# Low-half extraction for the first weight chunk moved from VectorE to TensorE and ScalarE, with the semaphores split to match

A Trainium2 kernel in raw Bass, reviewed for correctness before it was run.

## The reference

~~~python
import numpy as np
import jax
import jax.numpy as jnp
def _softmax(x, axis=-1):
    return jax.nn.softmax(x, axis=axis)
def _gelu(x):
    return jax.nn.gelu(x, approximate=True)
def _silu(x):
    return jax.nn.silu(x)
def _sigmoid(x):
    return jax.nn.sigmoid(x)
def _layernorm(x, axis=-1, eps=1e-05):
    m = jnp.mean(x, axis=axis, keepdims=True)
    v = jnp.var(x, axis=axis, keepdims=True)
    return (x - m) / jnp.sqrt(v + eps)
def _scatter_add(tgt, idx, src, axis=0):
    return tgt.at[idx].add(src)
def _segment_sum(src, seg, n):
    return jax.ops.segment_sum(src, seg, n)
kernel_name = 'mk_cond_seq_d1_seqx_r2_18eb6f'
def setup_inputs(seed: int=0):
    np.random.seed(seed)
    _w = jnp.asarray
    def _rec_inputs():
        import jax
        import jax.numpy as jnp
        _rk = jax.random.key(seed)
        x = -0.0003929 + 0.9999 * jax.random.normal(jax.random.fold_in(_rk, 1), (8, 512, 512), jnp.float32)
        _lenS = 512 - jax.random.randint(jax.random.fold_in(_rk, 7), (8,), 0, max(1, 512 // 4) + 1, jnp.int32)
        _lenS2 = 512 - jax.random.randint(jax.random.fold_in(_rk, 8), (8,), 0, max(1, 512 // 4) + 1, jnp.int32)
        cond_256 = -0.0209273 + 1.04763 * jax.random.normal(jax.random.fold_in(_rk, 11), (8, 128), jnp.float32)
        return (x, cond_256)
    x, cond_256 = _rec_inputs()
    def _L0_cond_setup():
        import jax, jax.numpy as jnp
        import numpy as np
        EPS = 1e-06
        def act_quant(x):
            scale = 127.0 / jnp.clip(jnp.max(jnp.abs(x), axis=-1, keepdims=True), 1e-05, None)
            return jnp.clip(jnp.round(x * scale), -128.0, 127.0) / scale
        def weight_quant(w):
            scale = 1.0 / jnp.clip(jnp.mean(jnp.abs(w)), 1e-05, None)
            return jnp.clip(jnp.round(w * scale), -1.0, 1.0) / scale
        key = jax.random.key(seed)
        k0, k1, k2, k3, k4 = jax.random.split(key, 5)
        B, S, D, FF, C = (4, 2048, 512, 2048, 128)
        return {'x': jax.random.normal(k0, (B, S, D), jnp.float32), 'cond': jax.random.normal(k1, (B, C), jnp.float32), 'norm_w': jax.random.normal(k2, (D, C), jnp.float32) * 0.02, 'up_w': jax.random.normal(k3, (2 * FF, D), jnp.float32) * 0.02, 'down_w': jax.random.normal(k4, (D, FF), jnp.float32) * 0.02}
    _L0_cond_all = _L0_cond_setup()
    _L0_cond_in = {k: v for k, v in _L0_cond_all.items() if k in ('norm_w', 'up_w', 'down_w')}
    del _L0_cond_all
    return {'x': x, 'cond_256': cond_256, 'L0_cond_norm_w': _L0_cond_in['norm_w'], 'L0_cond_up_w': _L0_cond_in['up_w'], 'L0_cond_down_w': _L0_cond_in['down_w']}
def reference(x, cond_256, L0_cond_norm_w, L0_cond_up_w, L0_cond_down_w):
    import jax
    import jax.numpy as jnp
    def _L0_cond_ref(x, cond, norm_w, up_w, down_w):
        import jax, jax.numpy as jnp
        import numpy as np
        EPS = 1e-06
        def act_quant(x):
            scale = 127.0 / jnp.clip(jnp.max(jnp.abs(x), axis=-1, keepdims=True), 1e-05, None)
            return jnp.clip(jnp.round(x * scale), -128.0, 127.0) / scale
        def weight_quant(w):
            scale = 1.0 / jnp.clip(jnp.mean(jnp.abs(w)), 1e-05, None)
            return jnp.clip(jnp.round(w * scale), -1.0, 1.0) / scale
        scale = cond @ norm_w.T + 1.0
        ms = jnp.mean(x * x, axis=-1, keepdims=True)
        h = x * (scale[:, None, :] * jax.lax.rsqrt(ms + EPS))
        u = h @ up_w.T
        val, gate = jnp.split(u, 2, axis=-1)
        h = val * jax.nn.gelu(gate, approximate=False)
        hq = h + jax.lax.stop_gradient(act_quant(h) - h)
        wq = down_w + jax.lax.stop_gradient(weight_quant(down_w) - down_w)
        y = hq @ wq.T
        return y + x
    x = _L0_cond_ref(x, cond_256, L0_cond_norm_w, L0_cond_up_w, L0_cond_down_w)
    return x
_drawn_inputs = setup_inputs
def setup_inputs(seed=0):
    import zlib
    import numpy as np
    out = dict(_drawn_inputs(seed))
    spreads = {}
    factors = {}
    for name, (base, spread) in spreads.items():
        noise = np.random.default_rng([zlib.crc32(name.encode()), seed]).standard_normal(out[name].shape)
        drawn = base * np.exp(spread * noise) if base else spread * noise
        out[name] = jnp.asarray(drawn.astype(out[name].dtype))
    for name, factor in factors.items():
        out[name] = (out[name] * factor).astype(out[name].dtype)
    return out
~~~

## The kernel before

This version passed the check below.

Parts that the change does not touch are left out, as marked.

~~~python
import concourse.bass as bass
from concourse import mybir
from contextlib import ExitStack
def gated_ffn_program(nc, x, cond, norm_w, up_w, down_w, out):
    F32, F16, I32 = mybir.dt.float32, mybir.dt.float16, mybir.dt.int32
    ALU, ACT, AX = mybir.AluOpType, mybir.ActivationFunctionType, mybir.AxisListType
    P = nc.NUM_PARTITIONS
    B, T, D = x.shape
    C = cond.shape[1]
    FF = down_w.shape[1]
    KT = D // P
    TT = T // P
    FT = FF // P
    VG = 2
    VC = 3
    LAST = B - 1
    BEFORE = LAST - 1
    H = T // 2
    KP = KT // 2
    MAGIC = 1.5 * 2.0 ** 23
    EXPONENT = 0x7F800000
    TINY = 2.0 ** -100
    W_GAIN = 2.0 ** 10
    H_GAIN = 2.0 ** 6
    RMS_EPS = 1e-6
    QMAX, QMIN, QEPS = 127.0, -128.0, 1e-5
    NA, NB = 7, 7
# ... lines 28 to 31 left out
    W_CHUNKS = [(0, 2), (2, 2), (4, 2), (6, 1)]
    NC = len(W_CHUNKS)
    CHUNK_OF = {A11: 0, S1: 0, S2: 1, S4: 1, A12: 2, S3: 2, A22: 3}
    MIX = 6
    X_CUTS = [(0, 3), (3, 4)]
    K_ORDER = [0, 2, 1, 3]
    KEPT = 4
    RING = 4
    LOADS = (FT - KEPT) // RING
    EARLY = 2
    PAIRS = FT // 2
    PAIR_ORDER = [(EARLY // 2 + i) % PAIRS for i in range(PAIRS)]
    QUANT_FROM = 2
    MAX_GROUPS = [(0, 2), (2, 4), (6, 3), (9, 3), (12, 3), (15, 1)]
    MAX_OPS = 2 * len(MAX_GROUPS) - 1
    MAX_AFTER = {s + n - 1: j for j, (s, n) in enumerate(MAX_GROUPS)}
    DOWN_AFTER = {10: 0, 12: 1, 13: 2, 14: 3}
    STAGED_AT = {0: 0, 1: 1, 3: 2, 5: 3}
    BY_TILE_FROM = 6
    WSTAGE = 3
    SQUARES_AT = {2: (0, 1), 3: (2, 3)}
    RMS_AT, REFINE_AT, NORMALISE_AT = 4, 5, 5
    XT_AT = {6: 0, 7: 1, 8: 2, 11: 3}
    XF_AT = {6: 0, 7: 1, 10: 2, 11: 3}
    XMIX_AT = {8: 0, 12: 1}
    XHI_AT = {8: 0, 9: 1, 12: 2, 13: 3}
    XLO_AT = {9: 0, 10: 1, 13: 2, 14: 3}
    PIECES = 2 * KT
    PC = FF // 2
    DW_SUM = {2 * i: i for i in range(PIECES)}
    DW_CLIP = {1 + i: i for i in range(PIECES)}
    DW_TERN = {2 + i: i for i in range(PIECES)}
# ... lines 64 to 67 left out
    SLOT = 2 * NA * KP * P
    scratch = nc.dram_tensor("w_scratch", (FT - KEPT, P, SLOT), F16, kind="Internal").ap()
    ctx = ExitStack()
    with ctx:
        def sb(name, shape, dt):
            return ctx.enter_context(nc.sbuf_tensor(name, shape, dt))
        def pb(name):
            return ctx.enter_context(nc.psum_tensor(name, [P, 512], F32))
        def sem(name):
            return ctx.enter_context(nc.semaphore(name))
        def at_least(engine, signal, n):
            if not isinstance(n, int) or n > 0:
                engine.wait_ge(signal, n)
        wslots = sb("wslots", [P, KEPT + RING, SLOT], F16)
        dT = sb("dT", [P, FT, D], F16)
        h = sb("h", [P, (FT + EARLY) * T], F32)
        q = sb("q", [P, FT * T], F16)
        xT = sb("xT", [P, 2 * 2 * KP * NB * H], F16)
        xin = sb("xin", [P, TT, D], F32)
        wst = sb("wst", [P, WSTAGE, VG, D], F32)
        dwb = sb("dwb", [P, 2, PC], F32)
        snapPU = sb("snapPU", [P, 2, T], F32)
        snapC = sb("snapC", [P, 2, T], F32)
        g = sb("g", [P, 2, T], F32)
        m = sb("m", [P, T], F32)
        mpart = sb("mpart", [P, T], F32)
        xf1 = sb("xf", [P, NB * H], F32)
        ident = sb("ident", [P, P], F32)
        ident16 = sb("ident16", [P, P], F16)
        ones = sb("ones", [P, P], F32)
        c_w = sb("c_w", [P, FT * VG], F32)
        inv_w = sb("inv_w", [P, FT * VG], F32)
        c_all = sb("c_all", [P, B * FT * VC], F32)
        c_b = sb("c_b", [P, B], F32)
        inv_b = sb("inv_b", [P, B], F32)
        scl = sb("scl", [P, KT * B], F32)
        bmax = sb("bmax", [P, B], F32)
        brow = sb("brow", [B, 1], F32)
        ss, ms, neg_half, r_pow, r_a, r_b, rstd, amax, amax_inv, qscale, dq = [
            sb(n, [P, TT], F32) for n in
            "ss ms neg_half r_pow r_a r_b rstd amax amax_inv qscale dq".split()]
        dq_end = sb("dq_end", [P, TT], F32)
        dwsum = sb("dwsum", [P, PIECES], F32)
        dwmean, sw, mdq = [sb(n, [P, 1], F32) for n in ("dwmean", "sw", "mdq")]
        xres = wst[:, 0, :, :]
        ystage = wst[:, 1, :, :]
        tern = wst[:, 2, :, :].rearrange("p v d -> p (v d)").bitcast(F16).rearrange("p (a f) -> p a f", a=2)
        squared = xf1[:, 0:TT * D // 2].bitcast(F16).rearrange("p (t d) -> p t d", d=D)
        q32 = q[:, :].bitcast(F32)
        kept = wslots[:, 0:KEPT, :].rearrange("p s n -> p (s n)")
# ... lines 118 to 139 left out
        def slot_of(s):
            return s if s < KEPT else KEPT + (s - KEPT) % RING
        def w_part(s, part, blk, n):
            return wslots[:, slot_of(s), (part * NA + blk) * KP * P:(part * NA + blk + n) * KP * P]
        def w_tile(s, part, blk, kp):
            at = ((part * NA + blk) * KP + kp) * P
            return wslots[:, slot_of(s), at:at + P]
        def wf(s):
            return q32[:, s % 2 * NA * KP * P:(s % 2 + 1) * NA * KP * P].rearrange("p (a n) -> p a n", a=NA)
        def x_part(b, part, kp, blk, n):
            at = b % 2 * (2 * KP * NB * H) + ((part * KP + kp) * NB + blk) * H
            return xT[:, bass.ds(at, n * H)]
# ... lines 152 to 166 left out
        BA = [pb("A0"), pb("A1")]
        BB = [pb("B0"), pb("B1")]
        X = pb("X")
        S = pb("S")
        Y = [pb("Y0"), pb("Y1")]
        WB = [S, Y[0], Y[1]]
        LASTY = [BA[0], BA[1], BB[0], BB[1]]
# ... lines 174 to 192 left out
        xn_ready = sem("xn_ready")
        xT_psum = sem("xT_psum")
        xf_ready = sem("xf_ready")
        xmix_steps = sem("xmix_steps")
        xhi_ready = sem("xhi_ready")
        xlo_ready = sem("xlo_ready")
        w_loaded = [sem(f"w_loaded{i}") for i in range(WSTAGE)]
        w_steps = sem("w_steps")
        w_scale_ready = sem("w_scale_ready")
        mix_steps = sem("mix_steps")
        wT_psum = sem("wT_psum")
        whi_ready = sem("whi_ready")
        wlo_ready = sem("wlo_ready")
        w_stored = sem("w_stored")
        w_in = [sem(f"w_in{i}") for i in range(RING)]
        c_ready = sem("c_ready")
        dw_loaded = [sem(f"dw_loaded{i}") for i in range(2)]
        dw_sums = sem("dw_sums")
        dw_total_psum = sem("dw_total_psum")
        dw_steps = sem("dw_steps")
        dw_scale_ready = sem("dw_scale_ready")
        dw_added = sem("dw_added")
        dw_clipped = sem("dw_clipped")
        dw_rounded = sem("dw_rounded")
        dT_psum = sem("dT_psum")
# ... lines 218 to 247 left out
        y_done = sem("y_done")
        xres_loaded = [sem(f"xres_loaded{i}") for i in range(2)]
        ystage_free = [sem(f"ystage_free{i}") for i in range(2)]
        tail_stored = sem("tail_stored")
        block = ctx.enter_context(nc.Block())
        @block.sync
        def _(sp):
            def load_w(p):
                if p >= WSTAGE:
                    sp.wait_ge(mix_steps, MIX * (p - WSTAGE) + 2)
                sp.dma_start(wst[:, p % WSTAGE], up_v[p]).then_inc(w_loaded[p % WSTAGE], 16)
            def store_slot(s):
                sp.wait_ge(wlo_ready, NC * (s + 1))
                sp.dma_start(scratch[s - KEPT], wslots[:, slot_of(s), :]).then_inc(w_stored, 16)
            def load_slot(b, s):
                sp.wait_ge(gate_psum, FT * b + (s - RING + 1 if s >= KEPT + RING else s - RING + 1 - KEPT))
                sp.dma_start(wslots[:, slot_of(s), :], scratch[s - KEPT]).then_inc(w_in[(s - KEPT) % RING], 16)
            def load_dw(i, n):
                k, a = divmod(i, 2)
                if n >= 2 and n < PIECES + 2:
                    sp.wait_ge(dw_sums, n - 1)
                elif n >= PIECES + 2:
                    sp.wait_ge(dw_rounded, n - PIECES - 1)
                sp.dma_start(dwb[:, i % 2, :], dw_v[k, a]).then_inc(dw_loaded[i % 2], 16)
            def load_x(b):
                sp.dma_start(xin[:, :, :], x_block(x_v, b)).then_inc(x_loaded, 16)
            def load_xres(b, t):
                sp.dma_start(xres[:, t % 2, :], x_tile(x_v, b, t)).then_inc(xres_loaded[t % 2], 16)
            def store_y(b, t):
                sp.wait_ge(y_done, TT * b + (t + 1))
                sp.dma_start(x_tile(out_v, b, t), ystage[:, t % 2, :]).then_inc(ystage_free[t % 2], 16)
            def batch(b, first=False, final=False):
                load_slot(b, 7)
                if not final:
                    sp.wait_ge(xT_psum, KT * b + KT)
                    load_x(b + 1)
                if first:
# ... lines 285 to 311 left out
                store_y(b - 1, 3)
            sp.dma_start(nw, norm_w.rearrange("(k p) c -> p k c", p=P)).then_inc(norm_w_loaded, 16)
            load_w(0)
            for t in range(TT):
                sp.dma_start(xin[:, t, :], x_tile(x_v, 0, t)).then_inc(x0_loaded[t], 16)
            for p in range(1, WSTAGE):
                load_w(p)
            sp.wait_ge(xT_psum, KT)
            load_x(1)
            load_dw(0, 0)
            load_dw(1, 1)
            for s in range(FT):
# ... lines 324 to 327 left out
                if s >= KEPT:
                    store_slot(s)
            sp.wait_ge(w_stored, 16 * (FT - KEPT))
            for s in range(4, 7):
                load_slot(1, s)
# ... lines 333 to 337 left out
            batch(LAST, final=True)
            sp.wait_ge(xT_psum, KT * B)
            load_x(LAST)
            for t in range(TT):
# ... lines 342 to 344 left out
            for t in range(TT):
                sp.wait_ge(y_done, TT * LAST + t + 1)
                sp.dma_start(out_v[LAST, :, t, :], ytail[:, t, :]).then_inc(tail_stored, 16)
            for i in range(2):
                sp.wait_ge(ystage_free[i], 16 + 16 * LAST * TT // 2)
            sp.wait_ge(tail_stored, 16 * TT)
        @block.gpsimd
        def _(pool):
            pool.memset(ident[:, :], 0.0).then_inc(ident_steps, 1)
            pool.memset(ones[:, :], 1.0)
            pool.memset(neg_half[:, :], -0.5)
            pool.wait_ge(ident_steps, 1)
            pool.affine_select(out=ident[:, :], in_=ident[:, :], compare_op=ALU.not_equal, fill=1.0,
                               base=0, pattern=[[-1, P]], channel_multiplier=1).then_inc(ident_steps, 1)
            pool.wait_ge(ident_steps, 2)
            pool.tensor_copy(ident16[:, :], ident[:, :]).then_inc(consts_ready, 1)
            def rsqrt(b):
                pool.wait_ge(ms_ready, b + 1)
                pool.tensor_tensor(r_pow[:, :], ms[:, :], neg_half[:, :], ALU.pow).then_inc(pow_ready, 1)
            def w_mix(p):
                f = wf(p)
                done = MIX * p
                pool.wait_ge(w_scale_ready, p + 1)
                if p >= 2:
                    pool.wait_ge(wT_psum, NC * (p - 1))
                pool.tensor_scalar(f[:, A21:A22 + 1, :].rearrange("p a n -> p (a n)"), wst[:, p % WSTAGE, 1, :],
                                   inv_w[:, VG * p + 1:VG * p + 2], 1.0, ALU.mult, ALU.mult).then_inc(mix_steps, 1)
                pool.tensor_scalar(f[:, A11:A12 + 1:A12 - A11, :],
                                   wst[:, p % WSTAGE, 0, :].rearrange("p (a n) -> p a n", a=2),
                                   inv_w[:, VG * p:VG * p + 1], 1.0, ALU.mult, ALU.mult).then_inc(mix_steps, 1)
                pool.wait_ge(mix_steps, done + 1)
                pool.tensor_tensor(f[:, S1, :], f[:, A21, :], f[:, A22, :], ALU.add).then_inc(mix_steps, 1)
# ... lines 377 to 398 left out
            def down_clip(i):
# ... lines 400 to 404 left out
                pool.tensor_scalar(dwb[:, i % 2, :], dwb[:, i % 2, :], MAGIC + 1.0, MAGIC - 1.0, ALU.min, ALU.max)\
                    .then_inc(dw_clipped, 1)
            def batch(b, first=False, final=False):
                for s in range(FT):
                    gate_second(b if s else b - 1, (s - 1) % FT)
# ... lines 410 to 434 left out
        def _(act):
# ... lines 436 to 448 left out
            def x_out(b, j, bank=X):
                k = K_ORDER[j]
                act.wait_ge(xT_psum, KT * b + (j + 1))
                if not is_first(b):
                    act.wait_ge(xlo_ready, 4 * b + (2 if j >= 2 else 0))
                act.activation(xf_of(b, k % KP)[:, k // KP * T:(k // KP + 1) * T], bank[:, :], ACT.Copy,
                               scale=scl_of(b, k)).then_inc(xf_ready, 1)
            def x_high(b, kp, cut):
                blk, n = X_CUTS[cut]
                act.wait_ge(xmix_steps, 8 * b + (4 * kp + (4 if cut else 2)))
                act.activation(x_part(b, 0, kp, blk, n), xf_of(b, kp)[:, blk * H:(blk + n) * H], ACT.Copy)\
                    .then_inc(xhi_ready, 1)
            def w_high(p, c):
                blk, n = W_CHUNKS[c]
                at = NC * p + c
                act.wait_ge(wT_psum, at + 1)
                if p >= KEPT + RING and c == 0:
                    act.wait_ge(w_stored, 16 * (p - KEPT - RING + 1))
                    act.wait_ge(gate_psum, p - RING + 1)
                act.activation(w_part(p, 0, blk, n), WB[at % 3][:, 0:n * KP * P], ACT.Copy).then_inc(whi_ready, 1)
            def snap_u3(b, s):
                act.wait_ge(u3_psum, FT * b + (s + 1))
                act.activation(snapC[:, s % 2, 0:H], BA[s % 2][:, 0:H], ACT.Copy).then_inc(u3_snap, 1)
            def snap_p1(b, s):
                act.wait_ge(p1_psum, FT * b + (s + 1))
                at_least(act, val_ready, FT * b + (s - 1))
                act.activation(snapPU[:, s % 2, 0:H], BA[s % 2][:, 0:H], ACT.Copy).then_inc(p1_snap, 1)
            def snap_p5(b, s):
                act.wait_ge(p5_psum, FT * b + (s + 1))
                act.activation(snapC[:, s % 2, H:T], BB[s % 2][:, H:T], ACT.Copy).then_inc(p5_snap, 1)
            def snap_u2(b, s):
                act.wait_ge(u2_psum, FT * b + (s + 1))
                act.activation(snapPU[:, s % 2, H:T], BA[s % 2][:, 0:H], ACT.Copy).then_inc(u2_snap, 1)
            def gelu_first(b, s):
                act.wait_ge(gate_psum, FT * b + (s + 1))
# ... lines 484 to 490 left out
            def add_magic(i):
                pair = h_tiles(LAST, 2 * PAIR_ORDER[i], 2)
                act.wait_ge(qe_clipped, i + 1)
                act.activation(pair, pair, ACT.Copy, bias=MAGIC).then_inc(qe_magic, 1)
            def q_round(i):
                act.wait_ge(qe_magic, (i + 1) // 2)
                act.activation(q_of(LAST, i), h_tiles(LAST, 2 * PAIR_ORDER[i], 2), ACT.Copy, bias=-MAGIC)\
                    .then_inc(qe_ready_act, 1)
            def x_ahead(b, s):
# ... lines 500 to 503 left out
                if s in XHI_AT:
                    x_high(b, *divmod(XHI_AT[s], 2))
            def batch(b, first=False, final=False):
                for s in range(FT):
                    of, before = (b, s - 1) if s else (b - 1, FT - 1)
                    snap_u3(of, before)
                    snap_p1(b, s)
                    snap_p5(b, s)
                    gelu_first(of, before)
                    snap_u2(b, s)
                    gelu_second(of, before)
                    if not final:
                        x_ahead(b + 1, s)
                    if first and s in DW_TERN:
                        i = DW_TERN[s]
                        act.wait_ge(dT_psum, i + 1)
                        act.activation(*dw_out(i), ACT.Copy).then_inc(dT_ready, 1)
            squares(0)
            for c in range(3):
                w_high(0, c)
            act.wait_ge(scl_ready, 1)
            for j in range(KT):
                x_out(0, j, X0[j])
            for cut in range(2):
                for kp in range(KP):
                    x_high(0, kp, cut)
            w_high(0, 3)
            for s in range(FT):
                if s > 0:
                    snap_u3(0, s - 1)
                snap_p1(0, s)
                snap_p5(0, s)
                if s + 1 < FT:
                    w_high(s + 1, 0)
                if s > 0:
                    act.wait_ge(c_ready, s)
                    gelu_first(0, s - 1)
                snap_u2(0, s)
                if s + 1 < FT:
                    w_high(s + 1, 1)
                if s > 0:
                    gelu_second(0, s - 1)
                if s + 1 < FT:
                    w_high(s + 1, 2)
                x_ahead(1, s)
                if s in DW_SUM:
                    i = DW_SUM[s]
                    act.wait_ge(dw_loaded[i % 2], 16 * (i // 2 + 1))
                    act.activation(dwb[:, i % 2, :], dwb[:, i % 2, :], ACT.Abs, accum_out=dwsum[:, i:i + 1])\
                        .then_inc(dw_sums, 1)
                if s + 1 < FT:
                    w_high(s + 1, 3)
            act.wait_ge(c_ready, FT + VC)
            batch(1, first=True)
            with act.Fori(2, LAST) as b:
                batch(b)
            batch(LAST, final=True)
            snap_u3(LAST, FT - 1)
            gelu_first(LAST, FT - 1)
# ... lines 563 to 567 left out
        def _(dve):
            def rms(b):
                dve.wait_ge(squares_ready, b + 1)
                dve.tensor_scalar(ms[:, :], ss[:, :], 1.0 / D, RMS_EPS, ALU.mult, ALU.add).then_inc(ms_ready, 1)
            def refine(b):
                dve.wait_ge(pow_ready, b + 1)
                dve.tensor_tensor(r_a[:, :], r_pow[:, :], r_pow[:, :], ALU.mult).then_inc(newton_steps, 1)
                dve.wait_ge(newton_steps, 3 * b + 1)
                dve.tensor_tensor(r_b[:, :], r_a[:, :], ms[:, :], ALU.mult).then_inc(newton_steps, 1)
                dve.wait_ge(newton_steps, 3 * b + 2)
                dve.tensor_scalar(r_a[:, :], r_b[:, :], -0.5, 1.5, ALU.mult, ALU.add).then_inc(newton_steps, 1)
                dve.wait_ge(newton_steps, 3 * b + 3)
                dve.tensor_tensor(rstd[:, :], r_pow[:, :], r_a[:, :], ALU.mult).then_inc(rstd_ready, 1)
            def normalise(b):
                dve.wait_ge(rstd_ready, b + 1)
                for t in range(TT):
                    dve.tensor_scalar(xin[:, t, :], xin[:, t, :], rstd[:, t:t + 1], None, ALU.mult).then_inc(xn_ready, 1)
            def x_mix_first(kp):
                f = xf_of(0, kp).rearrange("p (a t) -> p a t", a=NB)
# ... lines 587 to 593 left out
            def x_low(b, kp, cut, nth):
                blk, n = X_CUTS[cut]
                dve.wait_ge(xhi_ready, 4 * b + nth)
                dve.tensor_tensor(x_part(b, 1, kp, blk, n), xf_of(b, kp)[:, blk * H:(blk + n) * H],
                                  x_part(b, 0, kp, blk, n), ALU.subtract).then_inc(xlo_ready, 1)
            def w_scale(p):
                pair = slice(VG * p, VG * p + VG)
                dve.wait_ge(w_loaded[p % WSTAGE], 16 * (p // WSTAGE + 1))
                dve.tensor_reduce(inv_w[:, pair], wst[:, p % WSTAGE, :, :], AX.X, ALU.max,
                                  apply_absolute_value=True).then_inc(w_steps, 1)
                dve.wait_ge(w_steps, 3 * p + 1)
                dve.tensor_scalar(c_w[:, pair], inv_w[:, pair], TINY, 1.0 / W_GAIN, ALU.max, ALU.mult)\
# ... lines 606 to 610 left out
                dve.reciprocal(inv_w[:, pair], c_w[:, pair]).then_inc(w_scale_ready, 1)
            def w_low(p, c):
                blk, n = W_CHUNKS[c]
                at = NC * p + c
                dve.wait_ge(whi_ready, at + 1)
                dve.tensor_tensor(w_part(p, 1, blk, n), WB[at % 3][:, 0:n * KP * P], w_part(p, 0, blk, n), ALU.subtract)\
                    .then_inc(wlo_ready, 1)
            def c_first(p):
                pair = slice(VG * p, VG * p + VG)
# ... lines 620 to 626 left out
            def hidden(b, s):
# ... lines 628 to 630 left out
                dve.scalar_tensor_tensor(out=h_tile(b, s), in0=h_tile(b, s), scalar=c_of(b, s, 0), in1=g[:, s % 2, :],
                                         op0=ALU.mult, op1=ALU.mult).then_inc(h_ready, 1)
            def largest(b, s):
                if s not in MAX_AFTER:
# ... lines 635 to 642 left out
                dve.tensor_reduce(into[:, :], h_tiles(b, first, n).rearrange("p n t -> p t n"), AX.X, ALU.max,
                                  apply_absolute_value=True).then_inc(max_ready, 1)
                if j > 0:
                    dve.wait_ge(max_ready, MAX_OPS * b + 2 * j)
                    dve.tensor_tensor(m[:, :], m[:, :], mpart[:, :], ALU.max).then_inc(max_ready, 1)
            def quant_scale(b):
# ... lines 649 to 655 left out
                dve.wait_ge(amax_steps, 3 * b + 3)
                dve.tensor_scalar(qscale[:, :], amax_inv[:, :], QMAX, None, ALU.mult).then_inc(qscale_ready, 1)
                dve.tensor_scalar(dq_of(b)[:, :], amax[:, :], mdq[:, 0:1], None, ALU.mult).then_inc(dq_ready, 1)
            def q_scale(b, i):
                pair = h_tiles(b, 2 * PAIR_ORDER[i], 2)
# ... lines 661 to 678 left out
            def y_out(b, t, bank, res, stage):
                dve.wait_ge(dq_ready, b + 1)
                dve.wait_ge(y_psum, TT * b + (t + 1))
                dve.scalar_tensor_tensor(out=stage, in0=bank[:, :], scalar=dq_of(b)[:, t:t + 1], in1=res,
                                         op0=ALU.mult, op1=ALU.add).then_inc(y_done, 1)
            def staged_out(b, t):
                use = 32 * b + 16 * (t // 2 + 1)
# ... lines 686 to 688 left out
            def down_mean():
# ... lines 690 to 695 left out
                dve.reciprocal(sw[:, :], dwmean[:, :]).then_inc(dw_scale_ready, 1)
                dve.tensor_scalar(mdq[:, :], dwmean[:, :], 1.0 / QMAX, None, ALU.mult).then_inc(dw_steps, 1)
            def down_round(i):
                dve.wait_ge(dw_clipped, i + 1)
                at_least(dve, dT_psum, i - 1)
                dve.tensor_scalar(tern[:, i % 2, :], dwb[:, i % 2, :], MAGIC, None, ALU.subtract).then_inc(dw_rounded, 1)
            def batch(b, first=False, final=False):
                for s in range(FT):
                    if first and s == 0:
# ... lines 705 to 738 left out
            dve.tensor_reduce(bmax[:, :], scl[:, :].rearrange("p (k b) -> p b k", b=B), AX.X, ALU.max,
                              apply_absolute_value=True).then_inc(scl_steps, 1)
            dve.wait_ge(bmaxT_psum, 1)
            dve.tensor_reduce(brow[:, :], BA[1][0:B, 0:P], AX.X, ALU.max).then_inc(scl_steps, 1)
            rms(0)
            dve.wait_ge(bmax_psum, 1)
            dve.tensor_scalar(c_b[:, :], BA[0][:, 0:B], TINY, 1.0 / H_GAIN, ALU.max, ALU.mult).then_inc(scl_steps, 1)
            dve.wait_ge(scl_steps, 4)
            dve.tensor_scalar(c_b[:, :].bitcast(I32), c_b[:, :].bitcast(I32), EXPONENT, None, ALU.bitwise_and)\
               .then_inc(scl_steps, 1)
            dve.wait_ge(scl_steps, 5)
            dve.reciprocal(inv_b[:, :], c_b[:, :]).then_inc(scl_steps, 1)
            dve.wait_ge(scl_steps, 6)
            dve.tensor_tensor(scl[:, :].rearrange("p (k b) -> p k b", b=B), scl[:, :].rearrange("p (k b) -> p k b", b=B),
                              inv_b[:, :].unsqueeze(1).to_broadcast([P, KT, B]), ALU.mult).then_inc(scl_ready, 1)
            refine(0)
            normalise(0)
            w_scale(1)
            for c in range(3):
                w_low(0, c)
            dve.wait_ge(scl_ready, 1)
            c_first(0)
            for kp in range(KP):
                x_mix_first(kp)
            for cut in range(2):
                for kp in range(KP):
                    x_low(0, kp, cut, KP * cut + kp + 1)
            w_low(0, 3)
            w_scale(2)
            for s in range(FT):
                if s > 0:
                    value(0, s - 1)
                    if s + 2 < FT:
                        w_scale(s + 2)
                if s == RMS_AT:
                    rms(1)
                if s == REFINE_AT:
                    refine(1)
                    normalise(1)
                if s in XLO_AT:
                    x_low(1, *divmod(XLO_AT[s], 2), XLO_AT[s] + 1)
                if s + 1 < FT:
                    w_low(s + 1, 0)
                    c_first(s + 1)
                    w_low(s + 1, 1)
                if s > 0:
                    hidden(0, s - 1)
                    largest(0, s - 1)
                if s + 1 < FT:
                    w_low(s + 1, 2)
                    w_low(s + 1, 3)
            value(0, FT - 1)
            c_rest = c_all[:, FT * VC:B * FT * VC].rearrange("p (b n v) -> p b n v", b=LAST, v=VC)
            for v, of in enumerate((0, 1, 1)):
                dve.tensor_tensor(c_rest[:, :, :, v],
                                  c_w[:, of:FT * VG:VG].unsqueeze(1).to_broadcast([P, LAST, FT]),
                                  c_b[:, 1:B].unsqueeze(2).to_broadcast([P, LAST, FT]), ALU.mult).then_inc(c_ready, 1)
            dve.wait_ge(c_ready, FT + VC)
            batch(1, first=True)
            with dve.Fori(2, LAST) as b:
                batch(b)
            batch(LAST, final=True)
            hidden(LAST, FT - 1)
            largest(LAST, FT - 1)
# ... lines 803 to 814 left out
                y_out(LAST, t, LASTY[t], xin[:, t, :], ytail[:, t, :])
        @block.tensor
        def _(pe):
            def transpose_x(b, j, bank=X):
                k = K_ORDER[j]
                if j == 0:
                    pe.wait_ge(xn_ready, TT * b + TT)
                if not is_first(b):
                    pe.wait_ge(xf_ready, KT * b + j)
                for t in range(TT):
                    tr = pe.transpose(bank[:, t * P:(t + 1) * P], xin[:, t, k * P:(k + 1) * P], ident[:, :])
                tr.then_inc(xT_psum, 1)
            def transpose_w(p, c):
                blk, n = W_CHUNKS[c]
                at = NC * p + c
                if c == 0:
                    pe.wait_ge(mix_steps, MIX * (p + 1))
                if at >= 3:
                    pe.wait_ge(wlo_ready, at - 2)
                for a in range(n):
                    for kp in range(KP):
                        tr = pe.transpose(WB[at % 3][:, (a * KP + kp) * P:(a * KP + kp + 1) * P],
                                          wf(p)[:, blk + a, kp * P:(kp + 1) * P], ident[:, :])
                tr.then_inc(wT_psum, 1)
            def transpose_dw(i):
                pe.wait_ge(dw_rounded, i + 1)
                at_least(pe, dT_ready, i - 1)
                for j in range(PAIRS):
                    tr = pe.transpose(Y[i % 2][:, :].bitcast(F16)[:, j * P:(j + 1) * P],
                                      tern[:, i % 2, j * P:(j + 1) * P], ident16[:, :])
                tr.then_inc(dT_psum, 1)
            def product(into, b, s, a, bb, start, done):
                if is_first(b):
                    pe.wait_ge(wlo_ready, NC * s + CHUNK_OF[a] + 1)
                for kp in range(KP):
                    high, low = w_tile(s, 0, a, kp), w_tile(s, 1, a, kp)
                    xh, xl = x_part(b, 0, kp, bb, 1), x_part(b, 1, kp, bb, 1)
                    last = kp == KP - 1
                    pe.matmul(into, high, xh, start=(start and kp == 0), stop=False,
                              skip_group_check=not start)
                    pe.matmul(into, high, xl, start=False, stop=False, skip_group_check=not start)
                    mm = pe.matmul(into, low, xh, start=False, stop=last, skip_group_check=not start)
                if done is not None:
                    mm.then_inc(done, 1)
            def p1(b, s):
                at_least(pe, gelu1_done, FT * b + (s - 1))
                product(BA[s % 2][:, 0:H], b, s, A11, B11, True, p1_psum)
            def p5(b, s):
                at_least(pe, val_ready, FT * b + (s - 1))
                product(BB[s % 2][:, H:T], b, s, S1, T1, True, p5_psum)
            def p4(b, s):
                pe.wait_ge(u3_snap, FT * b + (s + 1))
                product(BA[s % 2][:, 0:H], b, s, A22, T4, False, gate_psum)
            def p6(b, s):
                pe.wait_ge(p1_snap, FT * b + (s + 1))
# ... lines 870 to 898 left out
            def down_tile(b, t, steps=range(FT)):
# ... lines 900 to 903 left out
                down(b, t, Y[t % 2], steps, 0, FT - 1)
            def batch(b, first=False, final=False):
                pe.wait_ge(xlo_ready, 4 * b + 4)
                for s in range(FT):
# ... lines 908 to 911 left out
                    if first and s == 0:
                        pe.wait_ge(dw_sums, PIECES)
                        pe.wait_ge(xf_ready, 2 * KT)
                        pe.matmul(X[:, 0:PIECES], ones[:, :], dwsum[:, :], start=True, stop=True).then_inc(dw_total_psum, 1)
                    p5(b, s)
                    p4(of, before)
# ... lines 918 to 923 left out
                        transpose_x(b + 1, XT_AT[s])
                    if first and s in DW_TERN:
                        transpose_dw(DW_TERN[s])
                    p3(b, s)
                    p2(b, s)
                    if s == 1:
                        spread_scale(b - 1)
                    p7(b, s)
                    if not final and s in DOWN_AFTER:
                        if first and s == min(DOWN_AFTER):
                            pe.wait_ge(dT_ready, PIECES)
                        down_tile(b - 1, DOWN_AFTER[s])
            pe.wait_ge(consts_ready, 1)
            pe.wait_ge(norm_w_loaded, 16)
            for k in range(KT):
                pe.transpose(BB[0][:, k * P:(k + 1) * P], nw[:, k, :], ident[:, :])
            pe.wait_ge(cond_loaded, 16)
            pe.transpose(BA[0][:, 0:B], cnd, ident[0:B, 0:B]).then_inc(condT_psum, 1)
            pe.wait_ge(condT_ready, 1)
            for k in range(KT):
                mm = pe.matmul(BB[1][:, k * B:(k + 1) * B], nwT[:, k, :], cndT, start=True, stop=True)
            mm.then_inc(scl_psum, 1)
            pe.wait_ge(scl_steps, 2)
            pe.transpose(BA[1][0:B, 0:P], bmax[:, :], ident[:, :]).then_inc(bmaxT_psum, 1)
            pe.wait_ge(scl_steps, 3)
            pe.transpose(BA[0][:, 0:B], brow[:, :].to_broadcast([B, P]), ident[0:B, 0:B]).then_inc(bmax_psum, 1)
            for c in range(3):
                transpose_w(0, c)
            for j in range(KT):
                transpose_x(0, j, X0[j])
            transpose_w(0, 3)
            for s in range(FT):
                if s == 0:
                    pe.wait_ge(xlo_ready, KP)
                p1(0, s)
                p5(0, s)
                if s + 1 < FT:
                    transpose_w(s + 1, 0)
                if s > 0:
                    p4(0, s - 1)
                if s == 0:
                    pe.wait_ge(xlo_ready, 2 * KP)
                p6(0, s)
                if s + 1 < FT:
                    transpose_w(s + 1, 1)
                p3(0, s)
                if s in XT_AT:
                    transpose_x(1, XT_AT[s])
                p2(0, s)
                if s + 1 < FT:
                    transpose_w(s + 1, 2)
                p7(0, s)
                if s + 1 < FT:
                    transpose_w(s + 1, 3)
            batch(1, first=True)
            with pe.Fori(2, LAST) as b:
                batch(b)
            batch(LAST, final=True)
            down_tile(BEFORE, 0, range(0, FT // 2))
            p4(LAST, FT - 1)
# ... lines 984 to 1004 left out
_INS = ["x", "cond_256", "L0_cond_norm_w", "L0_cond_up_w", "L0_cond_down_w"]
_OUTS = [((8, 512, 512), "float32")]
def kernel(**inputs):
# ... lines 1008 to 1013 left out
    for name in _INS:
        a = _np.ascontiguousarray(inputs[name])
        arrays[f"in_{name}_dram"] = a
        args.append(nc.dram_tensor(f"in_{name}_dram", a.shape, _mybir.dt.from_np(a.dtype), kind="ExternalInput").ap())
    for i, (shape, dtype) in enumerate(_OUTS):
        dt = _mybir.dt.from_np(_np.dtype(dtype))
        args.append(nc.dram_tensor(f"out_{i}_dram", shape, dt, kind="ExternalOutput").ap())
# ... lines 1021 to 1024 left out
~~~

## The change

The up-projection weights are split into an fp16 high part and an fp16 low part. This version takes the low part of the first chunk (A11 and S1) off the busy VectorE. TensorE subtracts the rounded high part inside the PSUM bank that still holds the fp32 transposes, using an fp16 matmul against minus identity that accumulates, and ScalarE then copies the remainder out as fp16. The single `wlo_ready` count becomes `wlo0_ready` for chunk 0 and `wlo_ready` for the other three chunks, with `low_done` mapping one to the other.

~~~diff
--- before.py
+++ after.py
@@ -93,8 +93,9 @@
         mpart = sb("mpart", [P, T], F32)
         xf1 = sb("xf", [P, NB * H], F32)
         ident = sb("ident", [P, P], F32)
         ident16 = sb("ident16", [P, P], F16)
+        minus16 = sb("minus16", [P, P], F16)
         ones = sb("ones", [P, P], F32)
         c_w = sb("c_w", [P, FT * VG], F32)
         inv_w = sb("inv_w", [P, FT * VG], F32)
         c_all = sb("c_all", [P, B * FT * VC], F32)
@@ -201,8 +202,10 @@
         w_scale_ready = sem("w_scale_ready")
         mix_steps = sem("mix_steps")
         wT_psum = sem("wT_psum")
         whi_ready = sem("whi_ready")
+        wlo_psum = sem("wlo_psum")
+        wlo0_ready = sem("wlo0_ready")
         wlo_ready = sem("wlo_ready")
         w_stored = sem("w_stored")
         w_in = [sem(f"w_in{i}") for i in range(RING)]
         c_ready = sem("c_ready")
@@ -256,9 +259,10 @@
                 if p >= WSTAGE:
                     sp.wait_ge(mix_steps, MIX * (p - WSTAGE) + 2)
                 sp.dma_start(wst[:, p % WSTAGE], up_v[p]).then_inc(w_loaded[p % WSTAGE], 16)
             def store_slot(s):
-                sp.wait_ge(wlo_ready, NC * (s + 1))
+                sp.wait_ge(wlo0_ready, s + 1)
+                sp.wait_ge(wlo_ready, (NC - 1) * (s + 1))
                 sp.dma_start(scratch[s - KEPT], wslots[:, slot_of(s), :]).then_inc(w_stored, 16)
             def load_slot(b, s):
                 sp.wait_ge(gate_psum, FT * b + (s - RING + 1 if s >= KEPT + RING else s - RING + 1 - KEPT))
                 sp.dma_start(wslots[:, slot_of(s), :], scratch[s - KEPT]).then_inc(w_in[(s - KEPT) % RING], 16)
@@ -356,8 +360,9 @@
             pool.wait_ge(ident_steps, 1)
             pool.affine_select(out=ident[:, :], in_=ident[:, :], compare_op=ALU.not_equal, fill=1.0,
                                base=0, pattern=[[-1, P]], channel_multiplier=1).then_inc(ident_steps, 1)
             pool.wait_ge(ident_steps, 2)
+            pool.tensor_scalar(minus16[:, :], ident[:, :], -1.0, 1.0, ALU.mult, ALU.mult).then_inc(consts_ready, 1)
             pool.tensor_copy(ident16[:, :], ident[:, :]).then_inc(consts_ready, 1)
             def rsqrt(b):
                 pool.wait_ge(ms_ready, b + 1)
                 pool.tensor_tensor(r_pow[:, :], ms[:, :], neg_half[:, :], ALU.pow).then_inc(pow_ready, 1)
@@ -465,8 +470,12 @@
                 if p >= KEPT + RING and c == 0:
                     act.wait_ge(w_stored, 16 * (p - KEPT - RING + 1))
                     act.wait_ge(gate_psum, p - RING + 1)
                 act.activation(w_part(p, 0, blk, n), WB[at % 3][:, 0:n * KP * P], ACT.Copy).then_inc(whi_ready, 1)
+            def w_low_first(p):
+                blk, n = W_CHUNKS[0]
+                act.wait_ge(wlo_psum, p + 1)
+                act.activation(w_part(p, 1, blk, n), WB[NC * p % 3][:, 0:n * KP * P], ACT.Copy).then_inc(wlo0_ready, 1)
             def snap_u3(b, s):
                 act.wait_ge(u3_psum, FT * b + (s + 1))
                 act.activation(snapC[:, s % 2, 0:H], BA[s % 2][:, 0:H], ACT.Copy).then_inc(u3_snap, 1)
             def snap_p1(b, s):
@@ -520,8 +529,9 @@
                         act.activation(*dw_out(i), ACT.Copy).then_inc(dT_ready, 1)
             squares(0)
             for c in range(3):
                 w_high(0, c)
+            w_low_first(0)
             act.wait_ge(scl_ready, 1)
             for j in range(KT):
                 x_out(0, j, X0[j])
             for cut in range(2):
@@ -539,8 +549,9 @@
                     act.wait_ge(c_ready, s)
                     gelu_first(0, s - 1)
                 snap_u2(0, s)
                 if s + 1 < FT:
+                    w_low_first(s + 1)
                     w_high(s + 1, 1)
                 if s > 0:
                     gelu_second(0, s - 1)
                 if s + 1 < FT:
@@ -753,9 +764,9 @@
                               inv_b[:, :].unsqueeze(1).to_broadcast([P, KT, B]), ALU.mult).then_inc(scl_ready, 1)
             refine(0)
             normalise(0)
             w_scale(1)
-            for c in range(3):
+            for c in range(1, 3):
                 w_low(0, c)
             dve.wait_ge(scl_ready, 1)
             c_first(0)
             for kp in range(KP):
@@ -777,9 +788,8 @@
                     normalise(1)
                 if s in XLO_AT:
                     x_low(1, *divmod(XLO_AT[s], 2), XLO_AT[s] + 1)
                 if s + 1 < FT:
-                    w_low(s + 1, 0)
                     c_first(s + 1)
                     w_low(s + 1, 1)
                 if s > 0:
                     hidden(0, s - 1)
@@ -823,15 +833,26 @@
                     pe.wait_ge(xf_ready, KT * b + j)
                 for t in range(TT):
                     tr = pe.transpose(bank[:, t * P:(t + 1) * P], xin[:, t, k * P:(k + 1) * P], ident[:, :])
                 tr.then_inc(xT_psum, 1)
+            def low_done(at):
+                p, c = divmod(at, NC)
+                if c == 0:
+                    pe.wait_ge(wlo0_ready, p + 1)
+                else:
+                    pe.wait_ge(wlo_ready, (NC - 1) * p + c)
+            def subtract_high(p):
+                blk, n = W_CHUNKS[0]
+                pe.wait_ge(whi_ready, NC * p + 1)
+                pe.matmul(WB[NC * p % 3][:, 0:n * KP * P], minus16[:, :], w_part(p, 0, blk, n), start=False, stop=True,
+                          skip_group_check=True).then_inc(wlo_psum, 1)
             def transpose_w(p, c):
                 blk, n = W_CHUNKS[c]
                 at = NC * p + c
                 if c == 0:
                     pe.wait_ge(mix_steps, MIX * (p + 1))
                 if at >= 3:
-                    pe.wait_ge(wlo_ready, at - 2)
+                    low_done(at - 3)
                 for a in range(n):
                     for kp in range(KP):
                         tr = pe.transpose(WB[at % 3][:, (a * KP + kp) * P:(a * KP + kp + 1) * P],
                                           wf(p)[:, blk + a, kp * P:(kp + 1) * P], ident[:, :])
@@ -844,9 +865,9 @@
                                       tern[:, i % 2, j * P:(j + 1) * P], ident16[:, :])
                 tr.then_inc(dT_psum, 1)
             def product(into, b, s, a, bb, start, done):
                 if is_first(b):
-                    pe.wait_ge(wlo_ready, NC * s + CHUNK_OF[a] + 1)
+                    low_done(NC * s + CHUNK_OF[a])
                 for kp in range(KP):
                     high, low = w_tile(s, 0, a, kp), w_tile(s, 1, a, kp)
                     xh, xl = x_part(b, 0, kp, bb, 1), x_part(b, 1, kp, bb, 1)
                     last = kp == KP - 1
@@ -932,9 +953,9 @@
                     if not final and s in DOWN_AFTER:
                         if first and s == min(DOWN_AFTER):
                             pe.wait_ge(dT_ready, PIECES)
                         down_tile(b - 1, DOWN_AFTER[s])
-            pe.wait_ge(consts_ready, 1)
+            pe.wait_ge(consts_ready, 2)
             pe.wait_ge(norm_w_loaded, 16)
             for k in range(KT):
                 pe.transpose(BB[0][:, k * P:(k + 1) * P], nw[:, k, :], ident[:, :])
             pe.wait_ge(cond_loaded, 16)
@@ -948,8 +969,9 @@
             pe.wait_ge(scl_steps, 3)
             pe.transpose(BA[0][:, 0:B], brow[:, :].to_broadcast([B, P]), ident[0:B, 0:B]).then_inc(bmax_psum, 1)
             for c in range(3):
                 transpose_w(0, c)
+            subtract_high(0)
             for j in range(KT):
                 transpose_x(0, j, X0[j])
             transpose_w(0, 3)
             for s in range(FT):
@@ -964,8 +986,9 @@
                 if s == 0:
                     pe.wait_ge(xlo_ready, 2 * KP)
                 p6(0, s)
                 if s + 1 < FT:
+                    subtract_high(s + 1)
                     transpose_w(s + 1, 1)
                 p3(0, s)
                 if s in XT_AT:
                     transpose_x(1, XT_AT[s])
~~~

## The check

The check is the build for the chip, then a run in the instruction-level simulator with its race detector on. The run must end, and the outputs must be finite and agree with the reference within bounds. The ways it can end:

A. it passes
B. a data race: two accesses to the same memory (SBUF, PSUM or DRAM) that nothing orders, a PSUM bank conflict among them
C. a semaphore race: a wait that different increments can meet, or an increment or clear that is not ordered with a wait and can change what the wait sees
D. deadlock or hang: instructions wait on each other for ever, whether the build finds the cycle, the simulator stops, or the run times out
E. NaN or inf turns up in an output or on the way
F. wrong values: finite, but they differ from the reference by more than the check allows
G. a read of memory that was never written or still holds another tile's data, or an access out of bounds
H. the build refuses the kernel: no space, an operand or instruction that the hardware rules do not allow, or a check of the builder such as low-precision accumulation
I. the chip stops the program with an error

## The review, before the run

**PSUM written bits under `subtract_high` (least trust).** `transpose_w(p, 0)` issues four fp32 transposes into one full 2 KiB bank, `WB[at % 3]`, at columns 0:128, 128:256, 256:384 and 384:512. `subtract_high` then issues one matmul over all 512 columns with `start=False`. This gives `w - high` only where the written bit is set.

The transposes must each behave as a start. The same three banks are transposed into again and again and held correct values before the change, so fp32 transposes cannot be adding to old data. The Trainium skill's PSUM page says a start clears the bits of the whole bank on the quadrants written, not only its own columns, and leaves the data alone. It also says four packed transposes are harmless because nothing accumulates afterwards. Here something does.

Bits after each transpose:
- After the first, 0:128 is set.
- After the second, only 128:256 is set.
- After the fourth, only 384:512 is set.

No other matmul touches the bank before the subtraction; `p4` and `p6` write elsewhere. So the subtraction adds on columns 384:512 and overwrites columns 0:384 with `-high`. `w_low_first` copies that into the low half.

For three of the four tiles `product` then computes `high*xh + high*xl - high*xh`, which is `high*xl`, roughly 2^-11 of the right product. One block of the chunk loses both `kp` halves and the other loses its first. A11 feeds P1 and S1 feeds P5, and the Winograd sums carry P1 into both value and gate.

The result stays finite. From the reference, u has a spread near 0.45, h near 0.11 and y near 0.07, on top of x near 1. Errors the size of y itself follow in every batch, because kept and stored slots both hold the bad low half. `skip_group_check=True` silences the group check, so nothing complains earlier.

**Semaphore counts.** `wlo_ready` now gets three increments per p, for c = 1, 2, 3. `low_done` waits for `(NC - 1) * p + c`, which is exactly that increment. `wlo0_ready` gets one per p and is waited as `p + 1`. `store_slot` waits for both totals. Each of the three signals has one producing engine. Safe.

**Bank order.** The subtraction waits `whi_ready >= NC * p + 1`, so ScalarE has finished reading. `w_low_first` waits `wlo_psum >= p + 1`. The next user of the bank is `at + 3`, which calls `low_done(at)`. For p = 0 that is `transpose_w(0, 3)` waiting `wlo0_ready >= 1`. Before batch 1 reuses S and Y, the products of tile 15 have waited on all four chunks. Safe.

**Deadlock.** In trip s, PE runs `p1`, `p5`, `transpose_w(s+1, 0)`, `p4`, `p6`, `subtract_high(s+1)`. ScalarE runs `w_high(s+1, 0)`, `gelu_first`, `snap_u2(s)`, `w_low_first(s+1)`. Each wait of these two on each other is met by something earlier in the other stream. In the prologue `subtract_high(0)` follows three transposes that do not depend on `w_low_first(0)`. No cycle between the two. A leftover wait on the old `wlo_ready` total in an omitted line would hang, but none is visible.

**Slot reuse.** `w_high(p, 0)` still carries the `w_stored` and `gate_psum` waits, and `w_low_first(p)` follows it on the same engine. Safe.

**Constants.** `minus16` and `ident16` each increment `consts_ready`, and PE waits for 2. Safe.

**Build rules.** Both matmul operands are fp16, the output is 512 fp32 columns in one bank, and `minus16` adds 256 bytes per partition. The visible tensors total about 212,000 bytes against about 212,800. It fits, narrowly.

**Numerics, had the bits been set.** The product with minus one is exact and the fp32 add is accurate, so the method itself is sound. One start for the whole bank, or a separate subtraction after each transpose, would be needed.

The remaining doubt is whether the simulator applies the clearing of a start to fp32 transposes.

A 0.15, B 0.02, C 0.01, D 0.03, E 0.01, F 0.74, G 0.01, H 0.02, I 0.01

Forecast: F

## The result

The version gave wrong values.

~~~text
output 0 (8, 512, 512): relative error 1.896e-01 (under 2e-2 is asked for); farthest at (2, 456, 465): -3.2606704235076904 for -1.8049094676971436
~~~

## The repair

A later version passed the same check. Against the failing version:

~~~diff
--- before.py
+++ after.py
@@ -200,19 +200,19 @@
         w_loaded = [sem(f"w_loaded{i}") for i in range(WSTAGE)]
         w_steps = sem("w_steps")
         w_scale_ready = sem("w_scale_ready")
         mix_steps = sem("mix_steps")
         wT_psum = sem("wT_psum")
         whi_ready = sem("whi_ready")
         wlo_psum = sem("wlo_psum")
         wlo0_ready = sem("wlo0_ready")
         wlo_ready = sem("wlo_ready")
-        w_stored = sem("w_stored")
+        w_stored = [sem(f"w_stored{i}") for i in range(RING)]
         w_in = [sem(f"w_in{i}") for i in range(RING)]
         c_ready = sem("c_ready")
         dw_loaded = [sem(f"dw_loaded{i}") for i in range(2)]
         dw_sums = sem("dw_sums")
         dw_total_psum = sem("dw_total_psum")
         dw_steps = sem("dw_steps")
         dw_scale_ready = sem("dw_scale_ready")
         dw_added = sem("dw_added")
         dw_clipped = sem("dw_clipped")
@@ -256,19 +256,19 @@
         @block.sync
         def _(sp):
             def load_w(p):
                 if p >= WSTAGE:
                     sp.wait_ge(mix_steps, MIX * (p - WSTAGE) + 2)
                 sp.dma_start(wst[:, p % WSTAGE], up_v[p]).then_inc(w_loaded[p % WSTAGE], 16)
             def store_slot(s):
                 sp.wait_ge(wlo0_ready, s + 1)
                 sp.wait_ge(wlo_ready, (NC - 1) * (s + 1))
-                sp.dma_start(scratch[s - KEPT], wslots[:, slot_of(s), :]).then_inc(w_stored, 16)
+                sp.dma_start(scratch[s - KEPT], wslots[:, slot_of(s), :]).then_inc(w_stored[(s - KEPT) % RING], 16)
             def load_slot(b, s):
                 sp.wait_ge(gate_psum, FT * b + (s - RING + 1 if s >= KEPT + RING else s - RING + 1 - KEPT))
                 sp.dma_start(wslots[:, slot_of(s), :], scratch[s - KEPT]).then_inc(w_in[(s - KEPT) % RING], 16)
             def load_dw(i, n):
                 k, a = divmod(i, 2)
                 if n >= 2 and n < PIECES + 2:
                     sp.wait_ge(dw_sums, n - 1)
                 elif n >= PIECES + 2:
                     sp.wait_ge(dw_rounded, n - PIECES - 1)
@@ -325,19 +325,20 @@
             load_dw(0, 0)
             load_dw(1, 1)
             for s in range(FT):
                 if s + WSTAGE < FT:
                     load_w(s + WSTAGE)
                 if s % 2 and s // 2 + 2 < PIECES:
                     load_dw(s // 2 + 2, s // 2 + 2)
                 if s >= KEPT:
                     store_slot(s)
-            sp.wait_ge(w_stored, 16 * (FT - KEPT))
+            for i in range(RING):
+                sp.wait_ge(w_stored[i], 16 * LOADS)
             for s in range(4, 7):
                 load_slot(1, s)
             load_dw(0, PIECES)
             load_dw(1, PIECES + 1)
             batch(1, first=True)
             with sp.Fori(2, LAST) as b:
                 batch(b)
             batch(LAST, final=True)
             sp.wait_ge(xT_psum, KT * B)
@@ -462,19 +463,19 @@
                 blk, n = X_CUTS[cut]
                 act.wait_ge(xmix_steps, 8 * b + (4 * kp + (4 if cut else 2)))
                 act.activation(x_part(b, 0, kp, blk, n), xf_of(b, kp)[:, blk * H:(blk + n) * H], ACT.Copy)\
                     .then_inc(xhi_ready, 1)
             def w_high(p, c):
                 blk, n = W_CHUNKS[c]
                 at = NC * p + c
                 act.wait_ge(wT_psum, at + 1)
                 if p >= KEPT + RING and c == 0:
-                    act.wait_ge(w_stored, 16 * (p - KEPT - RING + 1))
+                    act.wait_ge(w_stored[(p - KEPT) % RING], 16 * ((p - KEPT) // RING))
                     act.wait_ge(gate_psum, p - RING + 1)
                 act.activation(w_part(p, 0, blk, n), WB[at % 3][:, 0:n * KP * P], ACT.Copy).then_inc(whi_ready, 1)
             def w_low_first(p):
                 blk, n = W_CHUNKS[0]
                 act.wait_ge(wlo_psum, p + 1)
                 act.activation(w_part(p, 1, blk, n), WB[NC * p % 3][:, 0:n * KP * P], ACT.Copy).then_inc(wlo0_ready, 1)
             def snap_u3(b, s):
                 act.wait_ge(u3_psum, FT * b + (s + 1))
                 act.activation(snapC[:, s % 2, 0:H], BA[s % 2][:, 0:H], ACT.Copy).then_inc(u3_snap, 1)
@@ -848,20 +849,22 @@
             def transpose_w(p, c):
                 blk, n = W_CHUNKS[c]
                 at = NC * p + c
                 if c == 0:
                     pe.wait_ge(mix_steps, MIX * (p + 1))
                 if at >= 3:
                     low_done(at - 3)
                 for a in range(n):
                     for kp in range(KP):
-                        tr = pe.transpose(WB[at % 3][:, (a * KP + kp) * P:(a * KP + kp + 1) * P],
-                                          wf(p)[:, blk + a, kp * P:(kp + 1) * P], ident[:, :])
+                        tr = pe.matmul(WB[at % 3][:, (a * KP + kp) * P:(a * KP + kp + 1) * P],
+                                       wf(p)[:, blk + a, kp * P:(kp + 1) * P], ident[:, :], is_transpose=True,
+                                       start=(a == 0 and kp == 0), stop=(a == n - 1 and kp == KP - 1),
+                                       skip_group_check=True)
                 tr.then_inc(wT_psum, 1)
             def transpose_dw(i):
                 pe.wait_ge(dw_rounded, i + 1)
                 at_least(pe, dT_ready, i - 1)
                 for j in range(PAIRS):
                     tr = pe.transpose(Y[i % 2][:, :].bitcast(F16)[:, j * P:(j + 1) * P],
                                       tern[:, i % 2, j * P:(j + 1) * P], ident16[:, :])
                 tr.then_inc(dT_psum, 1)
             def product(into, b, s, a, bb, start, done):
~~~

## Which parts matter

Each of these was run through the same check:

- only the part of the repair at lines 857 to 858 (from `tr = pe.transpose(WB[at % 3][:, (a * KP + kp) * P:(a * KP + kp + 1) * `) of the failing version: passed the check

## Why

**The fault.** `subtract_high` accumulates onto four transposes that were issued as four separate groups in one PSUM bank. The transposes come from `transpose_w`:

`tr = pe.transpose(WB[at % 3][:, (a * KP + kp) * P:(a * KP + kp + 1) * P],`

Chunk 0 is `(0, 2)` in `W_CHUNKS`. With `KP` = 2 it has four 128-column tiles, which fill the 512 fp32 columns of one bank. Each transpose opens its own group. The Trainium skill's PSUM page states that such a start clears the written bits of the whole bank on the quadrants written, and leaves the data in place.

**Order of events for one chunk 0:**
1. Tile (a=0, kp=0) sets the bits of columns 0:128.
2. Tile (0, 1) clears the bank's bits and sets 128:256.
3. Tile (1, 0) clears again and sets 256:384.
4. Tile (1, 1) clears again and sets only 384:512.
5. `w_high` copies all 512 columns out. The data are right, so the high part is right.
6. `subtract_high` multiplies `minus16` by the high part over all 512 columns with `start=False`. On 384:512 it adds, giving `w - high`. On 0:384 the bits are clear, so it overwrites with `-high`.
7. `w_low_first` copies that bank into the low part.

In `product`, a damaged tile contributes `high*xh + high*xl - high*xh`, which is only `high*xl`. Three of the four weight tiles feeding A11 and S1 are thus nearly removed, in every slot. The result is finite and wrong: `relative error 1.896e-01 (under 2e-2 is asked for)`. `skip_group_check=True` on the matmul goes with no group check objecting; what that check would say without it was not run.

**The repair.** The lines that count are in `transpose_w`. Each transpose becomes `pe.matmul(..., is_transpose=True, ...)` with `start=(a == 0 and kp == 0)`. The first tile clears the bank once. The later tiles find their bits clear, overwrite old data and set their bits, with nothing clearing them again. All 512 bits are then set when the subtraction arrives, so it adds everywhere. This part alone passed the check, so it decides the case. It is a cure: the written-bit state changes and the arithmetic becomes the intended one.

**Unrelated lines.** The split of `w_stored` into one semaphore per ring slot, with its changed waits in the sync and `w_high` code, has no part in this failure. The run without it passed, and the version before the change passed with the single semaphore.

**Not settled.** No run shows the bits themselves or the bank's contents. The index values of A11 and S1 are in omitted lines, so which block loses both halves is open. The definition of the relative error is not shown, so the exact 0.1896 cannot be derived. The effect of `stop` and `skip_group_check` in the repair was not separated from that of `start`.

## On a chip

It would do harm on a chip: the low parts of the first chunk would be wrong and no error would be raised. This rests on the PSUM page of the Trainium skill, which gives the bank-wide clearing of bits and the overwrite where a bit is clear as measured on trn2; no chip run of this kernel is shown.

## The review in hindsight

The review was right. The deciding step was following the bits tile by tile up to "After the fourth, only 384:512 is set", and then noticing that, unlike ordinary packed transposes, "Here something does" accumulate afterwards. It also closed off the opposite reading: if the transposes carried no start, reuse of the banks would already have added to old data in the version that passed.

One estimate was low. "Errors the size of y itself" would give about 0.07 against x near 1, while the tool reports 0.19, if its relative error is a norm ratio. A likely reason, not measured, is that the damaged S1 is the sum of A21 and A22, so its product is wider than a plain weight product, and errors in value and gate multiply in h. The conclusion did not depend on this, since either figure exceeds 2e-2.

The first remedy it named, one start for the whole bank, is what the passing part does. The other, a separate subtraction after each transpose, was not run.

## What to carry to other kernels

When a matmul is added that accumulates onto data already in a PSUM bank, list every earlier write to that whole bank and mark which columns still have their written bit set. Packed fp32 transposes on the same partitions that each start a group are harmless while nothing accumulates after them, and leave only the last tile open to accumulation once something does. For fp32 tiles, check that the bank is started once and that the later tiles overwrite through clear bits; a transpose of 1- or 2-byte elements clears the bank's bits whatever its start flag, so this cure does not carry over to it. Treat a skipped group check as a place to do this count by hand.
